# A change to a kernel

A Trainium2 kernel in raw Bass. Each change is traced through the code before it is run; then its result is given, and at the end why.

## The inputs

From the reference program:

~~~python
kernel_name = 'mk_decoder_postln_d1_seqx_r8_ff77a2'
~~~

The reference program's inputs, by name, type and shape:

~~~text
x: float32 [128, 64, 128]
ctx_1024: float32 [128, 64, 128]
L0_attn_W_in: float32 [384, 128]
L0_attn_W_out: float32 [128, 128]
L0_attn_ln_g: float32 [128]
L0_attn_ln_b: float32 [128]
L0_xattn_ln1_g: float32 [128]
L0_xattn_ln1_b: float32 [128]
L0_xattn_ln2_g: float32 [128]
L0_xattn_ln2_b: float32 [128]
L0_xattn_Wq: float32 [128, 1024]
L0_xattn_Wkv: float32 [128, 2048]
L0_xattn_Wo: float32 [1024, 128]
L0_ffn_W1: float32 [8, 128, 512]
L0_ffn_b1: float32 [8, 512]
L0_ffn_W2: float32 [8, 512, 128]
L0_ffn_b2: float32 [8, 128]
L0_ffn_Wg: float32 [128, 8]
L0_ffn_bg: float32 [8]
~~~

## The kernel

This version passes the check below. Parts that the changes do not touch are left out, as marked.

~~~python
import concourse.bass as bass
from concourse import mybir
from contextlib import ExitStack
FFN_ROWS = 256
def ffn_tiles(tokens, experts):
    most = (2 * tokens + experts * (FFN_ROWS - 1)) // FFN_ROWS
    return -(-most // 8) * 8
def decoder_layer(nc, x, ctx_in, w_in, w_out, ln_g, ln_b, ln1_g, ln1_b, ln2_g, ln2_b,
                  w_q, w_kv, w_o, expert_w, w_g, b_g, rot_cos, rot_sin, batch_of, eye,
                  before, expert_ids, region_base, row_ids, tile_ids, x_rows, y_rows, out):
    F32 = mybir.dt.float32
    BF16 = mybir.dt.bfloat16
# ... lines 13 to 17 left out
    B, S, D = x.shape
    P = 128
# ... lines 20 to 37 left out
    TB = T // P
    CAP = N + T
    NF = ffn_tiles(N, E)
    ROW = D + 2
    RING, W_RING = 4, 8
    ZT = 4
    NZ = NT // ZT
    QS_SCALE = 1.0 / HD ** 0.5
    x_t = x.rearrange("(t b) s d -> t (b s) d", b=BT)
    ctx_t = ctx_in.rearrange("(t b) s d -> t (b s) d", b=BT)
    out_z = out.rearrange("(t b) s d -> t (b s) d", b=BT)
    ctx = ExitStack()
    with ctx:
        def sb(name, shape, dt=F32):
            return ctx.enter_context(nc.sbuf_tensor(name, shape, dt))
        def pb(name):
            return ctx.enter_context(nc.psum_tensor(name, [P, 512], F32))
        def sem(name):
            return ctx.enter_context(nc.semaphore(name))
        ident = sb("ident", [P, P])
        cosb = sb("cosb", [P, ROT])
        sinb = sb("sinb", [P, ROT])
        member = sb("member", [P, BT])
        m_half = sb("m_half", [P, ZT])
        gcol = sb("gcol", [P, 1])
        bcol = sb("bcol", [P, 1])
        g_ctx = sb("g_ctx", [P, 1])
# ... lines 65 to 71 stand in the diff
        value_w = sb("value_w", [P, H, D])
        win_raw = sb("win_raw", [P, 3, D])
        wout_raw = sb("wout_raw", [P, D])
        wq_raw = sb("wq_raw", [P, H * HD])
        wkv_raw = sb("wkv_raw", [P, 2 * H * HD])
        wo_raw = sb("wo_raw", [P, H // 2, D])
        wqT = sb("wqT", [P, H // 2, D])
        wkT = sb("wkT", [P, H // 2, D])
        wvT = sb("wvT", [P, H // 2, D])
        X_RING = 4
        x_raw = sb("x_raw", [P, X_RING, D])
        c_raw = sb("c_raw", [P, X_RING, D])
        st_in = sb("st_in", [P, 2, 2, 6])
        mv_in = sb("mv_in", [P, 2, 2, 2])
        ve_in = sb("ve_in", [P, 2, 2])
# ... lines 87 to 93 stand in the diff
        se_qk = sb("se_qk", [P, 2, 2])
        rs_qk = sb("rs_qk", [P, 2, 2])
        turned = sb("turned", [P, 2, 2, ROT])
        kv_prod = sb("kv_prod", [P, 2, D])
        k_pick = sb("k_pick", [P, 2, BT])
        yT = sb("yT", [P, 2, P])
        z1 = sb("z1", [P, 2, D])
        st_z1 = sb("st_z1", [P, 2, 6])
        mv_z1 = sb("mv_z1", [P, 2, 2])
        ve_z1 = sb("ve_z1", [P, 2, 2])
        rs_z1 = sb("rs_z1", [P, 2, 2])
        l_hat = sb("l_hat", [P, 2, D])
        KV_RING = 4
        kv_hi = sb("kv_hi", [P, KV_RING, BT, D], F32R)
        kv_lo = sb("kv_lo", [P, KV_RING, BT, D], F32R)
        kvT = sb("kvT", [P, 4, 4, S])
        lT_hi = sb("lT_hi", [P, 2, 2, P], F32R)
        lT_lo = sb("lT_lo", [P, 2, 2, P], F32R)
        u_sb = sb("u_sb", [P, 2, 2 * BT, H, S])
        tT = sb("tT", [P, 2, H, P])
        z2 = sb("z2", [P, 2, D])
        st_z2 = sb("st_z2", [P, 2, 6])
        mv_z2 = sb("mv_z2", [P, 2, 2])
        ve_z2 = sb("ve_z2", [P, 2, 1])
        rs_z2 = sb("rs_z2", [P, 2, 1])
        neg_max = sb("neg_max", [P, 2, UP])
        probs = sb("probs", [P, 2, UP, P])
# ... lines 121 to 202 left out
        ps_o = pb("ps_o")
# ... lines 204 to 208 left out
        def A_QKV(j):
            return chain_bank(j)[:, 0:3 * D]
        def A_XT(j):
            return chain_bank(j)[:, 384:512]
# ... lines 213 to 216 left out
        def A_O(j):
            return chain_bank(j)[:, 256:384]
        B_XT = ps_b[:, 0:P]
        B_RANK = ps_b[:, 128:128 + E]
        B_GATE = ps_b[:, 144:144 + E]
        KV_BACK = ps_b[:, 256:512]
        F_XT = [ps_o[:, 0:T], ps_a[:, 0:T]]
        F_H = [ps_s, [ps_pT, ps_b]]
        F_Y = [ps_t[:, 0:TB * D], ps_u[:, 0:TB * D]]
        def KVT(j):
            return (ps_pT if 2 <= j < 4 else ps_u)[:, 0:BT * P]
        def U_BANK(n):
            return ps_t if n < 8 and n % 2 else ps_u
        s_norm = sem("s_norm")
        s_rot = sem("s_rot")
        s_lat = sem("s_lat")
        s_gate = sem("s_gate")
        s_place = sem("s_place")
        s_ident = sem("s_ident")
        s_win = sem("s_win")
        s_wq = sem("s_wq")
        s_wkv = sem("s_wkv")
        s_wo = sem("s_wo")
        half_set = sem("half_set")
        win_kept = sem("win_kept")
        prep_ps = sem("prep_ps")
        prep_act = sem("prep_act")
# ... lines 244 to 250 stand in the diff
        t_ps t_done o_ps z2_done z2_stats z2_moments z2_eps z2_rstd x2_done
        x2T_ps x2T_done gate_ps logits_done gexp_done top_done top_at_done den_i_done
# ... lines 253 to 259 stand in the diff
         p_done, pT_ps, pT_hi_done, pT_lo_done, t_ps, t_done, o_ps, z2_done, z2_stats, z2_moments, z2_eps, z2_rstd,
         x2_done, x2T_ps, x2T_done, gate_ps, logits_done, gexp_done,
         top_done, top_at_done, den_i_done, weight_done, atf_done, picked_done, mask_done, seen_done, rows_kept,
         rids_kept, rank_ps, pos_all_done, pos_sel_done, pos_f_done, pos_done, pad_ready, cnt_ps, tab, tab_base,
         tab_ready, f_xT_ps, f_x_upper_done, f_xT_done, f_w_upper_done, f_w1_hi_done, f_w1_lo_done, f_h_ps, f_h_done, f_y_ps, f_yb_done, f_id_done, f_y_done, e_sum_done, e_z_done, e_stats,
         e_moments, e_eps, e_rstd, e_nm_done, e_out_done) = [sem(n) for n in names]
        s_out = [sem("s_out0"), sem("s_out1")]
        x_routed = [sem("x_routed0"), sem("x_routed1")]
        pad_filled = sem("pad_filled")
        f_in = [sem(f"f_in{q}") for q in range(RING)]
        fw_in = [sem(f"fw_in{q}") for q in range(W_RING)]
        y_routed = [sem(f"y_routed{q}") for q in range(RING)]
        e_in = [sem(f"e_in{q}") for q in range(RING)]
        def count(n):
            return max(n, 0) if isinstance(n, int) else n
        def settle(eng):
            eng.nop(nofuse=True)
        LAST = NT + 4
        def periods(eng, period):
            for t in range(LAST + 1):
                period(t, t % 4)
        def turns(n, step, by):
            for i in range(n):
                step(i, i % by)
        def rolled_turns(eng, n, step, by, tail=0):
            for i in range(by):
                step(i, i)
            if n - tail > by:
# ... lines 288 to 292 left out
        def on(t, lag):
            return not isinstance(t, int) or 0 <= t + lag < NT
# ... lines 295 to 300 left out
        banks = [ps_s[0], ps_s[1], ps_pT, ps_b, ps_t]
        BANKS = len(banks)
# ... lines 303 to 313 left out
        def prep_kept(at):
            if at in DVE_JOBS:
                return prep_dve, DVE_JOBS.index(at) + 1
            return prep_act, ACT_JOBS.index(at) + 1
        block = ctx.enter_context(nc.Block())
        @block.sync
        def _(sp):
            def load(j):
                q = j % X_RING
                sp.wait_ge(z1_done, count(j - (X_RING - 1)))
                sp.wait_ge(c_hat_done, count(j - (X_RING - 1)))
# ... lines 325 to 388 left out
        def _(pool):
# ... lines 390 to 401 left out
            def rstd(var, ve, rs, eps, moments, n_moments, eps_done, rstd_done, j):
                pool.wait_ge(moments, n_moments)
                nc.gpsimd.tensor_tensor(ve, var, eps[:, 0:var.shape[-1]], ALU.add).then_inc(eps_done, 1)
                pool.wait_ge(eps_done, j + 1)
                nc.gpsimd.tensor_tensor(rs, ve, m_half[:, 0:rs.shape[-1]], ALU.pow).then_inc(rstd_done, 1)
            def scale(t, k):
                n, sl = t * 4 + k, k % 2
                pool.wait_ge(inv_done, n + 1)
                pool.wait_ge(pT_ps, count(n - 1))
                nc.gpsimd.tensor_tensor(
                    probs_n[:, sl], probs[:, sl],
                    inv_sum[:, sl, :].rearrange("p (u o) -> p u o", o=1).to_broadcast([P, UP, P]),
                    ALU.mult).then_inc(p_done, 1)
            def route(j, q, sl):
                pool.wait_ge(rows_kept, j + 1)
                pool.wait_ge(rids_kept, j + 1)
                pool.wait_ge(weight_done, j + 1)
                pool.wait_ge(pos_done, j + 1)
                settle(pool)
                pool.indirect_dma_start(
                    out=x_rows, out_offset=bass.IndirectOffsetOnAxis(ap=pos_i[:, q, sl:sl + 1].bitcast(U32), axis=0),
                    in_=routed[:, q, sl], in_offset=None, bounds_check=E * CAP - 1,
                    oob_is_err=False).then_inc(x_routed[q], 16)
            def in_rstds(j):
                q = j % 2
                rstd(mv_in[:, q, :, 1], ve_in[:, q], rs_in[:, q], eps_ln, in_moments, 2 * j + 2, in_eps, in_rstd, j)
            def z1_rstds(j):
                q = j % 2
                rstd(mv_z1[:, q, 1:2].to_broadcast([P, 2]), ve_z1[:, q], rs_z1[:, q], eps_x1, z1_moments, j + 1, z1_eps, z1_rstd, j)
# ... lines 431 to 436 stand in the diff
                pool.wait_ge(kvT_ps, count(j - 1))
                nc.gpsimd.tensor_scalar(c_hat[:, q], c_raw[:, j % X_RING], mv_in[:, q, 1, 0:1], rs_in[:, q, 1:2],
                                        ALU.subtract, ALU.mult).then_inc(c_hat_done, 1)
            def latent_hat(j):
                q = j % 2
                pool.wait_ge(z1_rstd, j + 1)
                nc.gpsimd.tensor_scalar(l_hat[:, q], z1[:, q], mv_z1[:, q, 0:1], rs_z1[:, q, 1:2],
                                        ALU.subtract, ALU.mult).then_inc(l_hat_done, 1)
            def period(t, c):
                p = c % 2
                for k in range(UNITS):
                    if k == 0 and on(t, -2):
                        rstd(mv_z2[:, p, 1:2], ve_z2[:, p], rs_z2[:, p], eps_ln, z2_moments, t - 1, z2_eps, z2_rstd, t - 2)
                    if on(t, 0):
                        scale(t, k)
                    if k == 0 and on(t, 5):
                        in_rstds(t + 5)
                    if k == 0 and on(t, 4):
                        z1_rstds(t + 4)
                    if k == 1 and on(t, 5):
# ... lines 457 to 462 stand in the diff
                        route(t - 4, p, 0)
                    if k == 1 and on(t, -5):
                        route(t - 5, 1 - p, 1)
            pool.wait_ge(half_set, 7)
            in_rstds(0)
# ... lines 468 to 474 stand in the diff
            latent_hat(0)
# ... lines 476 to 491 stand in the diff
                pool.wait_ge(f_y_done, TB * (i + 1))
                settle(pool)
                pool.wait_ge(f_id_done, i + 1)
                for b in range(TB):
                    settle(pool)
                    pool.indirect_dma_start(
                        out=y_rows, out_offset=bass.IndirectOffsetOnAxis(ap=f_id[:, q % RING, b:b + 1].bitcast(U32), axis=0),
                        in_=f_y[:, q % RING, b], in_offset=None, bounds_check=2 * N - 1, oob_is_err=False).then_inc(y_routed[q % RING], 16)
            turns(NF, ffn, W_RING)
            def last(g, q):
                if not isinstance(g, int) or g < NZ:
                    pool.wait_ge(e_in[q], (g + (RING - q)) * (16 // RING))
                    pool.wait_ge(e_out_done, count(ZT * g - ZT * (RING - 1)))
                    nc.gpsimd.tensor_tensor(e_z[:, q, 0:ZT // 2], e_y[:, q, 0, 0:ZT // 2], e_y[:, q, 1, 0:ZT // 2],
                                            ALU.add).then_inc(e_sum_done, 1)
                if not isinstance(g, int) or g:
                    o = (q - 1) % RING
                    rstd(e_mv[:, o, :, 1], e_ve[:, o], e_rs[:, o], eps_out, e_moments, ZT * g, e_eps, e_rstd, g - 1)
            turns(NZ, last, RING)
            last(NZ, 0)
        @block.scalar
        def _(act):
            act.dma_start(win_raw[:], w_in.rearrange("(c p) d -> p c d", p=P)).then_inc(s_win, 16)
            act.dma_start(wout_raw[:], w_out).then_inc(s_win, 16)
            act.dma_start(gcol[:], ln_g.rearrange("(p o) -> p o", o=1)).then_inc(s_norm, 16)
            act.dma_start(bcol[:], ln_b.rearrange("(p o) -> p o", o=1)).then_inc(s_norm, 16)
            act.dma_start(cosb[:], rot_cos).then_inc(s_rot, 16)
            act.dma_start(sinb[:], rot_sin).then_inc(s_rot, 16)
            act.dma_start(member[:], batch_of).then_inc(s_rot, 16)
            def keep_prepared(at):
                kind, g, dst = jobs[at]
# ... lines 523 to 529 stand in the diff
                elif kind == "m":
                    nc.scalar.activation(heads_of(g, score_hi[:]), bank[:].rearrange("p (c d) -> p c d", c=4), ACT.Copy,
                                         scale=QS_SCALE).then_inc(prep_act, 1)
                else:
# ... lines 534 to 540 stand in the diff
                act.wait_ge(qkv_ps, j + 1)
                act.wait_ge(sq_done, 2 * j)
                nc.scalar.activation(qkv[:, q], A_QKV(j), ACT.Copy).then_inc(qkv_done, 1)
                for i in range(2):
                    nc.scalar.activation(sq_junk[:, i], A_QKV(j)[:, i * D:(i + 1) * D], ACT.Square,
                                         accum_out=ss_qk[:, q, i:i + 1]).then_inc(sq_done, 1)
            def keep_kvT(j):
                own = j % 4
                act.wait_ge(kvT_ps, j + 1)
                l_part, c_part = (KVT(j)[:, i * P:(i + 1) * P].rearrange("p (b s) -> p b s", b=BT) for i in range(2))
                nc.scalar.activation(kvT[:, own, 0:4:2], l_part, ACT.Identity, scale=g_lat[:, 0:1],
                                     bias=b_lat[:, 0:1]).then_inc(kvT_done, 1)
                nc.scalar.activation(lT_hi[:, own // 2, own % 2], KVT(j)[:, 0:P], ACT.Identity, scale=g_lat[:, 0:1],
                                     bias=b_lat[:, 0:1]).then_inc(kvT_done, 1)
                nc.scalar.activation(kvT[:, own, 1:4:2], c_part, ACT.Identity, scale=g_ctx[:, 0:1],
                                     bias=b_ctx[:, 0:1]).then_inc(kvT_done, 1)
            def keep_rows(j):
                act.wait_ge(kv_ps, j + 1)
                act.wait_ge(t_ps, count(4 * (j - 3)))
                nc.scalar.activation(kv_hi[:, j % KV_RING], KV_BACK.rearrange("p (b d) -> p b d", b=BT),
                                     ACT.Copy).then_inc(kv_hi_done, 1)
            def keep_u(n):
                h, pair = 2 * (n % 8), n // 8 % 2
                act.wait_ge(u_ps, n + 1)
                nc.scalar.activation(u_sb[:, pair, :, h:h + 2, :].rearrange("p n h s -> p h n s"),
                                     U_BANK(n)[:].rearrange("p (h n s) -> p h n s", h=2, s=S), ACT.Copy).then_inc(u_done, 1)
            def exps(t, k):
                n, sl = t * 4 + k, k % 2
# ... lines 569 to 574 left out
            def round_pT(t, k):
# ... lines 576 to 578 left out
                nc.scalar.activation(pT_hi[:, ss], ps_pT[:], ACT.Copy).then_inc(pT_hi_done, 1)
            def keep_t(t, k, p):
# ... lines 581 to 585 left out
                nc.scalar.activation(tT[:, pp, hf * HH:(hf + 1) * HH, b * S:(b + 1) * S],
                                     ps_t[:].rearrange("p (h q) -> p h q", q=S), ACT.Copy).then_inc(t_done, 1)
            def period(t, c):
                p = c % 2
                p3, p2, p1 = (p + 3) % 2, p, (p + 1) % 2
                for k in range(UNITS):
# ... lines 592 to 605 left out
                    if k == 3 and on(t, -2):
                        act.wait_ge(x2T_ps, t - 1)
                        nc.scalar.activation(x2T[:, p], B_XT, ACT.Copy).then_inc(x2T_done, 1)
# ... lines 609 to 617 left out
            act.wait_ge(s_norm, 32)
# ... lines 619 to 660 left out
            def upper_weights(i, q):
                act.wait_ge(f_w_upper_done, i + 1)
                nc.scalar.activation(f_w1_hi[:, q % 2], f_w_upper[:, q % 2], ACT.Copy).then_inc(f_w1_hi_done, 1)
# ... lines 664 to 675 left out
            def last(g, q):
                act.wait_ge(e_nm_done, g + 1)
                act.wait_ge(s_out[q % 2], (g - q % 2) * 8)
                for c in range(ZT):
                    nc.scalar.activation(e_out[:, q % 2, c], e_z[:, q, c], ACT.Identity, scale=e_rs[:, q, c:c + 1],
# ... lines 681 to 687 left out
        def _(dve):
# ... lines 689 to 691 left out
            nc.vector.memset(ones_row[:], 1.0).then_inc(pad_ready, 1)
            nc.vector.memset(seen[:, 0], 0.0).then_inc(seen_done, 1)
            def keep_prepared(at):
                kind, g, dst = jobs[at]
                bank = banks[at % BANKS]
                if kind == "m":
                    dve.wait_ge(prep_act, ACT_JOBS.index(at) + 1)
                    nc.vector.scalar_tensor_tensor(heads_of(g, score_lo[:]), bank[:].rearrange("p (c d) -> p c d", c=4), QS_SCALE,
                                                   heads_of(g, score_hi[:]).bitcast(F32), ALU.mult, ALU.subtract).then_inc(prep_dve, 1)
                    return
                dve.wait_ge(prep_ps, at + 1)
                if kind == "t":
                    nc.vector.tensor_copy(dst, bank[:]).then_inc(prep_dve, 1)
                else:
                    nc.vector.tensor_copy(dst, bank[:].rearrange("p (c d) -> p c d", c=4)).then_inc(prep_dve, 1)
            def in_sums(j):
                dve.wait_ge(x_in[j % X_RING], 16 * (j // X_RING + 1))
                settle(dve)
                nc.vector.bn_stats(st_in[:, j % 2, 0], x_raw[:, j % X_RING]).then_inc(in_stats, 1)
                dve.wait_ge(c_in[j % X_RING], 16 * (j // X_RING + 1))
                settle(dve)
                nc.vector.bn_stats(st_in[:, j % 2, 1], c_raw[:, j % X_RING]).then_inc(in_stats, 1)
            def in_mean(j, i):
                dve.wait_ge(in_stats, 2 * j + i + 1)
                settle(dve)
                nc.vector.bn_aggr(mv_in[:, j % 2, i], st_in[:, j % 2, i]).then_inc(in_moments, 1)
            def in_hats(j):
# ... lines 719 to 724 stand in the diff
                pairs = qk(j).rearrange("p w (i two) -> p w i two", two=2)
                trn = turned[:, j % 2].rearrange("p w (i two) -> p w i two", two=2)
                sn = sinb[:].rearrange("p (o i two) -> p o i two", o=1, two=2)
                dve.wait_ge(qkv_done, j + 1)
                for i in range(2):
                    nc.vector.tensor_tensor(trn[:, :, :, i], pairs[:, :, :, 1 - i],
                                            sn[:, :, :, i].to_broadcast([P, 2, ROT // 2]), ALU.mult).then_inc(rot_turned, 1)
            def rot_cos_part(j):
                dve.wait_ge(rot_turned, 2 * j + 2)
                nc.vector.tensor_tensor(qk(j), qk(j), cosb[:].rearrange("p (o d) -> p o d", o=1).to_broadcast([P, 2, ROT]),
                                        ALU.mult).then_inc(rot_cosed, 1)
            def rot_add(j):
                dve.wait_ge(rot_cosed, j + 1)
                nc.vector.tensor_tensor(qk(j), qk(j), turned[:, j % 2], ALU.add).then_inc(rot_done, 1)
            def pick_keys(j):
                dve.wait_ge(qk_rstd, j + 1)
                nc.vector.tensor_scalar(k_pick[:, j % 2], member[:], rs_qk[:, j % 2, 1:2], None, ALU.mult).then_inc(pick_done, 1)
            def kv_product(j):
                dve.wait_ge(rot_done, j + 1)
                nc.vector.tensor_tensor(kv_prod[:, j % 2], qkv[:, j % 2, D:2 * D], qkv[:, j % 2, 2 * D:3 * D],
                                        ALU.mult).then_inc(kvp_done, 1)
            def scale_queries(j):
                dve.wait_ge(at_ps, j + 1)
                for b in range(BT):
                    nc.vector.tensor_scalar(yT[:, j % 2, b * S:(b + 1) * S], A_QT(j)[:, b * S:(b + 1) * S],
                                            A_AT(j)[:, b:b + 1], None, ALU.mult).then_inc(yT_done, 1)
            def z1_sum(j):
                dve.wait_ge(wo_ps, j + 1)
                dve.wait_ge(qk_rstd, j + 1)
                nc.vector.scalar_tensor_tensor(z1[:, j % 2], A_O(j), rs_qk[:, j % 2, 0:1], x_raw[:, j % X_RING], ALU.mult, ALU.add).then_inc(z1_done, 1)
# ... lines 755 to 762 left out
            def x1_norm(j):
                dve.wait_ge(z1_rstd, j + 1)
                nc.vector.tensor_scalar(rows[:, j % ROWS_RING], z1[:, j % 2], mv_z1[:, j % 2, 0:1], rs_z1[:, j % 2, 0:1],
                                        ALU.subtract, ALU.mult).then_inc(x1_done, 1)
            def rows_low(j):
                dve.wait_ge(kv_hi_done, j + 1)
                nc.vector.tensor_tensor(kv_lo[:, j % KV_RING], KV_BACK.rearrange("p (b d) -> p b d", b=BT),
                                        kv_hi[:, j % KV_RING].bitcast(F32), ALU.subtract).then_inc(kv_lo_done, 1)
            def split_latents(j):
# ... lines 772 to 774 left out
                nc.vector.tensor_tensor(lT_lo[:, pair, l].rearrange("p (b s) -> p b s", s=S), kvT[:, c3, 0:4:2],
                                        lT_hi[:, pair, l].bitcast(F32).rearrange("p (b s) -> p b s", s=S),
                                        ALU.subtract).then_inc(lT_done, 1)
            def period(t, c):
# ... lines 779 to 790 left out
                def keep_pT(k):
                    m, ss = t * 4 + (k - 1), (k - 1) % 2
                    dve.wait_ge(pT_hi_done, m + 1)
                    nc.vector.tensor_tensor(pT_lo[:, ss], ps_pT[:], pT_hi[:, ss].bitcast(F32), ALU.subtract).then_inc(pT_lo_done, 1)
                def z2_sum():
                    dve.wait_ge(o_ps, t - 1)
                    dve.wait_ge(x1_done, t - 1)
                    nc.vector.tensor_tensor(z2[:, p], ps_o[:, 0:D], rows[:, (t - 2) % ROWS_RING], ALU.add).then_inc(z2_done, 1)
# ... lines 799 to 806 left out
                def x2_norm():
                    dve.wait_ge(z2_rstd, t - 1)
                    nc.vector.tensor_scalar(rows[:, (t - 2) % ROWS_RING], z2[:, p], mv_z2[:, p, 0:1], rs_z2[:, p, 0:1],
                                            ALU.subtract, ALU.mult).then_inc(x2_done, 1)
                def gate_logits():
                    dve.wait_ge(gate_ps, t - 2)
                    nc.vector.tensor_tensor(logits[:, p3], B_GATE, bg_sb[:], ALU.add).then_inc(logits_done, 1)
# ... lines 814 to 817 left out
                def gate_shift():
                    dve.wait_ge(top_done, t - 2)
                    nc.vector.tensor_scalar(neg_top[:, p3], top[:, p3, 0:1], -1.0, None, ALU.mult).then_inc(neg_top_done, 1)
# ... lines 821 to 835 left out
                def gate_mask():
                    dve.wait_ge(picked_done, t - 2)
                    nc.vector.tensor_tensor(mask[:, p3], picked[:, p3, 0], picked[:, p3, 1], ALU.add).then_inc(mask_done, 1)
                def seen_add():
                    dve.wait_ge(mask_done, t - 3)
                    dve.wait_ge(rank_ps, t - 4)
                    nc.vector.tensor_tensor(seen[:, 1 - p], seen[:, p], mask[:, p], ALU.add).then_inc(seen_done, 1)
                def route_rows():
                    dve.wait_ge(x_routed[p], (t - (p + 4)) * 16)
                    dve.wait_ge(den_i_done, t - 3)
                    nc.vector.tensor_scalar(routed[:, p, :, D], gexp[:, p], den_i[:, p, 0:1], 2.0,
                                            ALU.mult, ALU.mult).then_inc(weight_done, 1)
# ... lines 848 to 853 left out
                def place_all():
                    dve.wait_ge(rank_ps, t - 3)
                    nc.vector.tensor_tensor(pos_all[:, p], B_RANK, rbase[:], ALU.add).then_inc(pos_all_done, 1)
                def place_picked():
                    dve.wait_ge(pos_all_done, t - 3)
                    nc.vector.tensor_tensor(pos_sel[:, p], picked[:, p], pos_all[:, p:p + 1].to_broadcast([P, 2, E]),
                                            ALU.mult).then_inc(pos_sel_done, 1)
                def place_sum():
                    dve.wait_ge(pos_sel_done, t - 3)
                    nc.vector.tensor_reduce(pos_f[:, p], pos_sel[:, p], axis=AX.X, op=ALU.add).then_inc(pos_f_done, 1)
# ... lines 864 to 885 left out
                if on(t, 4):
                    z1_sum(t + 4)
                if on(t, -4):
                    seen_add()
                if on(t, 4):
                    z1_sums(t + 4)
                if on(t, 4):
                    z1_mean(t + 4)
                if on(t, 0):
                    row_max(1)
                if unit_on(t, -1):
                    keep_pT(0)
                if on(t, -3):
                    gate_logits()
                if on(t, -2):
                    x2_norm()
                if on(t, -3):
                    gate_top()
                if on(t, 5):
                    in_hats(t + 5)
                if on(t, -3):
                    gate_shift()
                if on(t, 0):
                    inverse_sum(1)
                if on(t, 4):
                    x1_norm(t + 4)
                if unit_on(t, 0):
# ... lines 913 to 918 stand in the diff
                    gate_top_at()
                if on(t, 0):
                    inverse_sum(2)
                if on(t, -4):
                    place_all()
                if unit_on(t, 1):
                    keep_pT(2)
                if on(t, 0):
                    row_max(3)
                if on(t, -3):
                    gate_inverse()
                if on(t, 5):
                    rot_turn(t + 5)
                if on(t, -3):
                    gate_ids()
                if on(t, 5):
                    rot_cos_part(t + 5)
                if on(t, -3):
                    gate_picked()
                if on(t, 5):
                    rot_add(t + 5)
                if on(t, 5):
                    pick_keys(t + 5)
                    kv_product(t + 5)
                if on(t, 0):
                    inverse_sum(3)
                if on(t, -4):
                    place_picked()
                if on(t, -4):
                    place_sum()
                if on(t, -3):
                    gate_mask()
                if on(t, -4):
                    place_int()
                if unit_on(t, 2):
                    keep_pT(3)
                if on(t, 5):
                    scale_queries(t + 5)
            def stats(j):
                in_sums(j)
                in_mean(j, 0)
                in_mean(j, 1)
            def rotate(j):
                rot_turn(j)
                rot_cos_part(j)
                rot_add(j)
            def pick(j):
                pick_keys(j)
                kv_product(j)
            def residual(j):
                z1_sum(j)
                z1_sums(j)
                z1_mean(j)
            stats(0)
            stats(1)
# ... lines 974 to 979 stand in the diff
            dve.wait_ge(s_rot, 48)
            rotate(0)
            keep_prepared(5)
            pick(0)
            rotate(1)
            scale_queries(0)
            stats(2)
            pick(1)
            residual(0)
            keep_prepared(7)
            scale_queries(1)
            in_hats(2)
            x1_norm(0)
# ... lines 993 to 1000 stand in the diff
            keep_prepared(10)
            split_latents(0)
            rotate(3)
            scale_queries(2)
            keep_prepared(12)
            split_latents(1)
            keep_prepared(14)
            residual(2)
            pick(3)
            stats(4)
            x1_norm(2)
            scale_queries(3)
            rows_low(0)
# ... lines 1014 to 1019 stand in the diff
            rotate(4)
            x1_norm(3)
            pick(4)
            split_latents(2)
            scale_queries(4)
            periods(dve, period)
            steps = [0]
            def then(ins):
                steps[0] += 1
                ins.then_inc(tab, 1)
                dve.wait_ge(tab, steps[0])
            dve.wait_ge(cnt_ps, 1)
            dve.wait_ge(pad_ready, 5)
            then(nc.vector.tensor_scalar(cnt_up[:], B_RANK[0:1], float(T - 1), None, ALU.add))
            nc.vector.tensor_tensor(pad_f[:], B_RANK[0:1], rbase[0:1], ALU.add).then_inc(tab_base, 1)
            then(nc.vector.tensor_copy(cnt_i[:], cnt_up[:]))
            dve.wait_ge(tab_base, 1)
            nc.vector.tensor_copy(pad_i[:], pad_f[:]).then_inc(tab_ready, 1)
            then(nc.vector.tensor_scalar(nt_i[:], cnt_i[:], T.bit_length() - 1, None, ALU.arith_shift_right))
            then(nc.vector.tensor_copy(nt_f[:], nt_i[:]))
            then(nc.vector.tensor_tensor_scan(cum_nt[:], ones_row[:], nt_f[:], 0.0, ALU.mult, ALU.add))
            over_tiles = lambda ap: ap.rearrange("p (o e) -> p o e", o=1).to_broadcast([1, NF, E])
            then(nc.vector.tensor_tensor(past[:], over_tiles(cum_nt[:]),
                                         tids[:].rearrange("p (i o) -> p i o", o=1).to_broadcast([1, NF, E]), ALU.is_le))
            then(nc.vector.tensor_tensor(past_nt[:], past[:], over_tiles(nt_f[:]), ALU.mult))
            then(nc.vector.tensor_reduce(ex_f[:], past[:], axis=AX.X, op=ALU.add))
            then(nc.vector.tensor_reduce(start_f[:], past_nt[:], axis=AX.X, op=ALU.add))
            then(nc.vector.tensor_scalar(valid_f[:], ex_f[:], E - 0.5, float(T), ALU.is_lt, ALU.mult))
            then(nc.vector.tensor_tensor(blk_f[:], tids[:], start_f[:], ALU.subtract))
            then(nc.vector.tensor_tensor(blk_v[:], blk_f[:], valid_f[:], ALU.mult))
            then(nc.vector.scalar_tensor_tensor(base_f[:], ex_f[:], float(CAP), blk_v[:], ALU.mult, ALU.add))
# ... lines 1051 to 1053 left out
            def rowsT(i, q):
# ... lines 1055 to 1060 left out
                nc.vector.tensor_tensor(f_xT_lo[:, q % 2], F_XT[q % 2], f_x_upper[:, q % 2], ALU.subtract).then_inc(f_xT_done, 1)
            def split_weights(i, q):
# ... lines 1063 to 1068 left out
                nc.vector.tensor_tensor(f_w1_lo[:, q % 2], f_w[q][:, 0:F], f_w_upper[:, q % 2], ALU.subtract).then_inc(f_w1_lo_done, 1)
            def result(i, q):
                dve.wait_ge(f_y_ps, i + 1)
                dve.wait_ge(f_y_done, count(TB * i - TB))
                nc.vector.tensor_tensor(f_yb[:, q % 2], F_Y[q % 2].rearrange("p (b d) -> p b d", d=D),
                                        f_w[q][:, B2_AT:B2_AT + D].rearrange("p (o d) -> p o d", o=1).to_broadcast([P, TB, D]),
                                        ALU.add).then_inc(f_yb_done, 1)
# ... lines 1076 to 1078 left out
                for b in range(TB):
                    nc.vector.scalar_tensor_tensor(f_y[:, q % RING, b], f_yb[:, q % 2, b], f_x[:, q % RING, b, D:D + 1],
                                                   f_x[:, q % RING, b, 0:D], ALU.mult, ALU.add).then_inc(f_y_done, 1)
# ... lines 1082 to 1091 left out
            def last(g, q):
                if not isinstance(g, int) or g < NZ:
# ... lines 1094 to 1096 left out
                    nc.vector.tensor_tensor(e_z[:, q, ZT // 2:ZT], e_y[:, q, 0, ZT // 2:ZT], e_y[:, q, 1, ZT // 2:ZT],
                                            ALU.add).then_inc(e_z_done, 1)
# ... lines 1099 to 1107 left out
                if not isinstance(g, int) or g:
                    o = (q - 1) % RING
                    dve.wait_ge(e_rstd, g)
                    nc.vector.scalar_tensor_tensor(e_nm[:, o], e_mv[:, o, :, 0], -1.0, e_rs[:, o], ALU.mult, ALU.mult).then_inc(e_nm_done, 1)
# ... lines 1112 to 1114 left out
        def _(pe):
            pe.wait_ge(s_ident, 16)
            pe.wait_ge(s_win, 32)
            def prepare(at):
                kind, what, _ = jobs[at]
                bank = banks[at % BANKS]
# ... lines 1121 to 1133 left out
                for c in range(4):
                    o = bank[:, c * P:(c + 1) * P]
# ... lines 1136 to 1178 left out
                b = (k - 2) % 4 // 2
                own = m // 4 % KV_RING
                pe.wait_ge(pT_hi_done, m + 1)
                pe.wait_ge(kv_lo_done, m // 4 + 1)
                pe.wait_ge(t_done, m)
                nc.tensor.matmul(ps_t[:], kv_hi[:, own, b], pT_hi[:, ss], start=True, stop=False)
                nc.tensor.matmul(ps_t[:], kv_lo[:, own, b], pT_hi[:, ss], start=False, stop=False)
                pe.wait_ge(pT_lo_done, m + 1)
                nc.tensor.matmul(ps_t[:], kv_hi[:, own, b], pT_lo[:, ss], start=False, stop=True).then_inc(t_ps, 1)
            def latents_part(n):
                pair = n // 8 % 2
                if n % 4 == 0:
                    tiles = min(n // 4 + 2, NT) if n >= 8 else 2
                    pe.wait_ge(lT_done, tiles)
                    pe.wait_ge(kvT_done, 3 * tiles)
                pe.wait_ge(u_done, n if n >= 8 else count(n - 1))
                l_hi = lT_hi[:, pair].rearrange("p l s -> p (l s)")
                l_lo = lT_lo[:, pair].rearrange("p l s -> p (l s)")
                for j in range(2):
                    h = 2 * (n % 8) + j
                    u = U_BANK(n)[:, j * 2 * P:(j + 1) * 2 * P]
                    nc.tensor.matmul(u, score_hi[:, h], l_hi, start=True, stop=False)
                    nc.tensor.matmul(u, score_hi[:, h], l_lo, start=False, stop=False)
                    last = nc.tensor.matmul(u, score_lo[:, h], l_hi, start=False, stop=True)
                last.then_inc(u_ps, 1)
            def turn_x(j):
                pe.wait_ge(x_hat_done, j + 1)
                pe.wait_ge(z1_done, count(j if j >= FILL else j - 1))
# ... lines 1207 to 1213 stand in the diff
                nc.tensor.transpose(A_QT(j), qkv[:, j % 2, 0:D], ident[:])
                nc.tensor.matmul(A_AT(j), kv_prod[:, j % 2], k_pick[:, j % 2], start=True, stop=True).then_inc(at_ps, 1)
            def project(j):
                pe.wait_ge(yT_done, 2 * j + 2)
                nc.tensor.matmul(A_O(j), yT[:, j % 2], woutT[:], start=True, stop=True).then_inc(wo_ps, 1)
            def turn_latents(j):
                pe.wait_ge(l_hat_done, j + 1)
                pe.wait_ge(c_hat_done, j + 1)
                pe.wait_ge(kvT_done, 3 * j)
                nc.tensor.transpose(KVT(j)[:, 0:P], l_hat[:, j % 2], ident[:])
                last = nc.tensor.transpose(KVT(j)[:, P:2 * P], c_hat[:, j % 2], ident[:])
                last.then_inc(kvT_ps, 1)
            def turn_rows_back(j):
                pe.wait_ge(kv_lo_done, min(j, 2))
                for b in range(BT):
                    last = nc.tensor.transpose(KV_BACK[:, b * D:(b + 1) * D],
                                               kvT[:, j % 4, 2 * b:2 * b + 2].rearrange("p n s -> p (n s)"), ident[:])
                last.then_inc(kv_ps, 1)
            def period(t, c):
                p = c % 2
                p3, p1 = (p + 3) % 2, (p + 1) % 2
                for k in range(UNITS):
                    if on(t, 0):
                        score(t, k, c)
                    if k == 0 and unit_on(t, -2):
                        weigh(t, 0, p)
                    if k and pair_on(t, p):
# ... lines 1241 to 1255 left out
                        if pair_on(t, p):
                            latents_part(4 * t + 8)
                    if k == 2 and on(t, -4):
                        pe.wait_ge(mask_done, t - 3)
                        pe.wait_ge(seen_done, t - 3)
                        pe.wait_ge(logits_done, min(t - 2, NT))
                        pe.wait_ge(kv_lo_done, min(t + 3, NT))
                        nc.tensor.matmul(B_RANK, ones[:], seen[:, p], start=True, stop=False)
                        nc.tensor.matmul(B_RANK, tri_bf[:], mask[:, p], start=False, stop=True).then_inc(rank_ps, 1)
                    if k == 3 and on(t, -2):
                        pe.wait_ge(x2_done, t - 1)
                        pe.wait_ge(pos_all_done, count(t - 3))
                        pe.wait_ge(kv_lo_done, min(t + 3, NT))
                        nc.tensor.transpose(B_XT, rows[:, (t - 2) % ROWS_RING], ident[:]).then_inc(x2T_ps, 1)
                    if k == 2 and on(t, 5):
                        make_qkv(t + 5)
                    if k and unit_on(t, k - 2):
                        weigh(t, k, p)
                    if k == 1 and on(t, 5):
                        turn_x(t + 5)
                    if k == 1 and on(t, 2):
                        pe.wait_ge(logits_done, count(t - 2))
                        turn_rows_back(t + 2)
                    if k == 3 and on(t, 4):
                        pe.wait_ge(u_done, 4 * t + 12)
                        turn_latents(t + 4)
                    if k == 3 and on(t, 5):
                        turn_queries(t + 5)
# ... lines 1284 to 1290 stand in the diff
            prepare(3)
            make_qkv(1)
            prepare(4)
            prepare(5)
            prepare(6)
            turn_queries(0)
            prepare(7)
            turn_queries(1)
            pe.wait_ge(prep_act, 1)
            project(0)
            prepare(8)
            project(1)
            prepare(9)
            turn_x(2)
            make_qkv(2)
            turn_x(3)
            prepare(10)
            turn_latents(0)
            prepare(11)
            make_qkv(3)
            turn_queries(2)
            turn_latents(1)
            prepare(12)
            prepare(13)
            project(2)
            prepare(14)
            turn_queries(3)
            for kept in range(TURNED, len(jobs)):
# ... lines 1319 to 1440 left out
~~~

## The check

Each version is built for the chip and then run in the instruction-level simulator with its race detector on. The run must end, and the outputs must be finite and agree with the reference within bounds. A version can fail by a data race, a semaphore race, a deadlock, NaN or inf, wrong values, a read of memory that it has not written, or a refusal by the build. The simulator fills memory that was never written with NaN and refuses most reads of bytes that still belong to an earlier tile.

## Change 1, to the kernel above

~~~diff
--- before.py
+++ after.py
@@ -65,7 +65,8 @@
         b_ctx = sb("b_ctx", [P, 1])
         g_lat = sb("g_lat", [P, 1])
         b_lat = sb("b_lat", [P, 1])
-        winT = sb("winT", [P, 3 * D])
+        winT_hi = sb("winT_hi", [P, 3 * D], F32R)
+        winT_lo = sb("winT_lo", [P, 3 * D], F32R)
         woutT = sb("woutT", [P, D])
         score_hi = sb("score_hi", [P, H, D], F32R)
         score_lo = sb("score_lo", [P, H, D], F32R)
@@ -87,7 +88,9 @@
         rs_in = sb("rs_in", [P, 2, 2])
         x_hat = sb("x_hat", [P, 2, D])
         c_hat = sb("c_hat", [P, 2, D])
-        xnT = sb("xnT", [P, 2, D])
+        xn_full = sb("xn_full", [P, 2, D])
+        xnT_hi = sb("xnT_hi", [P, 2, D], F32R)
+        xnT_lo = sb("xnT_lo", [P, 2, D], F32R)
         qkv = sb("qkv", [P, 2, 3 * D])
         sq_junk = sb("sq_junk", [P, 2, D])
         ss_qk = sb("ss_qk", [P, 2, 2])
@@ -244,7 +247,7 @@
         prep_dve = sem("prep_dve")
         x_in = [sem(f"x_in{q}") for q in range(X_RING)]
         c_in = [sem(f"c_in{q}") for q in range(X_RING)]
-        names = """in_stats in_moments in_eps in_rstd x_hat_done c_hat_done xT_ps xnT_done qkv_ps qkv_done sq_done
+        names = """in_stats in_moments in_eps in_rstd x_hat_done c_hat_done xT_ps xnT_done xn_full_done xnT_lo_done qkv_ps qkv_done sq_done
         qk_eps qk_rstd rot_turned rot_cosed rot_done kvp_done pick_done at_ps yT_done wo_ps
         neg_top_done g_lat_set kv_ps z1_done z1_stats z1_moments z1_eps z1_rstd x1_done l_hat_done
         kv_hi_done kv_lo_done kvT_ps kvT_done lT_done u_ps u_done s_ps max_done exp_done inv_done p_done pT_ps pT_hi_done pT_lo_done
@@ -253,7 +256,7 @@
         weight_done atf_done picked_done mask_done seen_done rows_kept rids_kept rank_ps pos_all_done pos_sel_done pos_f_done
         pos_done pad_ready cnt_ps tab tab_base tab_ready f_xT_ps f_x_upper_done f_xT_done f_w_upper_done f_w1_hi_done f_w1_lo_done f_h_ps f_h_done f_y_ps f_yb_done f_id_done f_y_done
         e_sum_done e_z_done e_stats e_moments e_eps e_rstd e_nm_done e_out_done""".split()
-        (in_stats, in_moments, in_eps, in_rstd, x_hat_done, c_hat_done, xT_ps, xnT_done, qkv_ps, qkv_done, sq_done,
+        (in_stats, in_moments, in_eps, in_rstd, x_hat_done, c_hat_done, xT_ps, xnT_done, xn_full_done, xnT_lo_done, qkv_ps, qkv_done, sq_done,
          qk_eps, qk_rstd, rot_turned, rot_cosed, rot_done, kvp_done, pick_done, at_ps, yT_done, wo_ps,
          neg_top_done, g_lat_set, kv_ps, z1_done, z1_stats, z1_moments, z1_eps, z1_rstd, x1_done, l_hat_done,
          kv_hi_done, kv_lo_done, kvT_ps, kvT_done, lT_done, u_ps, u_done, s_ps, max_done, exp_done, inv_done,
@@ -431,6 +434,11 @@
             def qk_rstds(j):
                 q = j % 2
                 rstd(ss_qk[:, q], se_qk[:, q], rs_qk[:, q], eps_l2, sq_done, 2 * j + 2, qk_eps, qk_rstd, j)
+            def x_low(j):
+                q = j % 2
+                pool.wait_ge(xn_full_done, j + 1)
+                pool.wait_ge(xnT_done, j + 1)
+                nc.gpsimd.tensor_tensor(xnT_lo[:, q], xn_full[:, q], xnT_hi[:, q].bitcast(F32), ALU.subtract).then_inc(xnT_lo_done, 1)
             def ctx_hat(j):
                 q = j % 2
                 pool.wait_ge(in_rstd, j + 1)
@@ -457,6 +465,8 @@
                         ctx_hat(t + 5)
                     if k == 1 and on(t, 4):
                         latent_hat(t + 4)
+                    if k == 1 and on(t, 5):
+                        x_low(t + 5)
                     if k == 2 and on(t, 5):
                         qk_rstds(t + 5)
                     if k == 3 and on(t, -4):
@@ -468,7 +478,9 @@
             in_rstds(1)
             ctx_hat(0)
             ctx_hat(1)
+            x_low(0)
             qk_rstds(0)
+            x_low(1)
             qk_rstds(1)
             in_rstds(2)
             z1_rstds(0)
@@ -476,16 +488,19 @@
             z1_rstds(1)
             latent_hat(1)
             in_rstds(3)
+            x_low(2)
             qk_rstds(2)
             ctx_hat(2)
             ctx_hat(3)
             z1_rstds(2)
+            x_low(3)
             qk_rstds(3)
             latent_hat(2)
             in_rstds(4)
             z1_rstds(3)
             latent_hat(3)
             ctx_hat(4)
+            x_low(4)
             qk_rstds(4)
             periods(pool, period)
             def ffn(i, q):
@@ -523,7 +538,7 @@
                 bank = banks[at % BANKS]
                 act.wait_ge(prep_ps, at + 1)
                 if kind == "in":
-                    nc.scalar.activation(winT[:], bank[:, 0:3 * D], ACT.Copy).then_inc(win_kept, 1)
+                    nc.scalar.activation(winT_hi[:], bank[:, 0:3 * D], ACT.Copy).then_inc(win_kept, 1)
                     nc.scalar.activation(woutT[:], bank[:, 3 * D:4 * D], ACT.Copy, scale=0.5).then_inc(prep_act, 1)
                 elif kind == "t":
                     nc.scalar.activation(dst, bank[:], ACT.Copy).then_inc(prep_act, 1)
@@ -534,7 +549,7 @@
                     nc.scalar.activation(dst, bank[:].rearrange("p (c d) -> p c d", c=4), ACT.Copy).then_inc(prep_act, 1)
             def x_turned(j):
                 act.wait_ge(xT_ps, j + 1)
-                nc.scalar.activation(xnT[:, j % 2], A_XT(j), ACT.Identity, scale=gcol[:, 0:1],
+                nc.scalar.activation(xnT_hi[:, j % 2], A_XT(j), ACT.Identity, scale=gcol[:, 0:1],
                                      bias=bcol[:, 0:1]).then_inc(xnT_done, 1)
             def keep_qkv(j):
                 q = j % 2
@@ -719,6 +734,10 @@
                 dve.wait_ge(in_rstd, j + 1)
                 nc.vector.tensor_scalar(x_hat[:, j % 2], x_raw[:, j % X_RING], mv_in[:, j % 2, 0, 0:1], rs_in[:, j % 2, 0:1],
                                         ALU.subtract, ALU.mult).then_inc(x_hat_done, 1)
+            def x_full(j):
+                dve.wait_ge(xnT_done, j + 1)
+                nc.vector.tensor_scalar(xn_full[:, j % 2], A_XT(j), gcol[:, 0:1], bcol[:, 0:1],
+                                        ALU.mult, ALU.add).then_inc(xn_full_done, 1)
             def qk(j):
                 return qkv[:, j % 2, 0:2 * D].rearrange("p (w d) -> p w d", w=2)[:, :, 0:ROT]
             def rot_turn(j):
@@ -913,6 +932,8 @@
                     keep_pT(1)
                 if on(t, 0):
                     row_max(2)
+                if on(t, 5):
+                    x_full(t + 5)
                 if on(t, 2):
                     rows_low(t + 2)
                 if on(t, -3):
@@ -974,6 +995,11 @@
             in_hats(0)
             keep_prepared(1)
             in_hats(1)
+            dve.wait_ge(s_norm, 32)
+            x_full(0)
+            dve.wait_ge(prep_act, 1)
+            nc.vector.tensor_tensor(winT_lo[:], banks[0][:, 0:3 * D], winT_hi[:].bitcast(F32), ALU.subtract).then_inc(win_kept, 1)
+            x_full(1)
             dve.wait_ge(s_lat, 64)
             nc.vector.tensor_scalar(g_lat[:], g_lat[:], (1 + EPS_LN) ** -0.5, None, ALU.mult).then_inc(g_lat_set, 1)
             keep_prepared(3)
@@ -993,8 +1019,10 @@
             residual(1)
             keep_prepared(8)
             stats(3)
+            x_full(2)
             x1_norm(1)
             in_hats(3)
+            x_full(3)
             rotate(2)
             keep_prepared(9)
             pick(2)
@@ -1014,6 +1042,7 @@
             in_hats(4)
             residual(3)
             rows_low(1)
+            x_full(4)
             dve.wait_ge(s_gate, 32)
             dve.wait_ge(s_place, 64)
             nc.vector.tensor_copy(tri_bf[:], tri[:]).then_inc(pad_ready, 1)
@@ -1207,7 +1236,10 @@
                 nc.tensor.transpose(A_XT(j), x_hat[:, j % 2], ident[:]).then_inc(xT_ps, 1)
             def make_qkv(j):
                 pe.wait_ge(xnT_done, j + 1)
-                nc.tensor.matmul(A_QKV(j), xnT[:, j % 2], winT[:], start=True, stop=True).then_inc(qkv_ps, 1)
+                nc.tensor.matmul(A_QKV(j), xnT_hi[:, j % 2], winT_hi[:], start=True, stop=False)
+                nc.tensor.matmul(A_QKV(j), xnT_hi[:, j % 2], winT_lo[:], start=False, stop=False)
+                pe.wait_ge(xnT_lo_done, j + 1)
+                nc.tensor.matmul(A_QKV(j), xnT_lo[:, j % 2], winT_hi[:], start=False, stop=True).then_inc(qkv_ps, 1)
             def turn_queries(j):
                 pe.wait_ge(kvp_done, j + 1)
                 pe.wait_ge(pick_done, j + 1)
@@ -1284,7 +1316,7 @@
             prepare(0)
             turn_x(0)
             prepare(1)
-            pe.wait_ge(win_kept, 1)
+            pe.wait_ge(win_kept, 2)
             make_qkv(0)
             prepare(2)
             turn_x(1)
~~~

### Trace

**Step 1. The hunks in order.**
- SBUF: `winT` becomes `winT_hi` and `winT_lo`, both F32R `[P, 3*D]`.
- SBUF: `xnT` becomes `xn_full`, `xnT_hi` and `xnT_lo`, each with two slots.
- Semaphores: `xn_full_done` and `xnT_lo_done` are added at the same place in the name string and in the tuple.
- Pool: new `x_low(j)` waits on `xn_full_done` and `xnT_done`, then writes `xnT_lo`.
- Pool period: `x_low(t+5)` is added at k == 1, after `latent_hat(t+4)`.
- Pool prologue: `x_low(0..4)` is added, each just before `qk_rstds` of the same index.
- ACT: writes `winT_hi` and `xnT_hi` in place of the old names.
- DVE: new `x_full(j)` reads `A_XT(j)` in PSUM. It has calls in the period and the prologue. `winT_lo` is formed from `banks[0]`, with a second increment of `win_kept`.
- PE: `make_qkv` becomes three matmuls, with a wait on `xnT_lo_done` before the third. The wait on `win_kept` goes from 1 to 2.

**Step 2. Operands and first writers.** `x_low` has SBUF operands only, so GpSimd never touches PSUM. `x_full` and the `winT_lo` subtract have one PSUM tensor input each. `gcol` and `bcol` are covered on DVE by `dve.wait_ge(s_norm, 32)`, and only two transfers count on `s_norm`. The matmul pairs are F32R on both sides, like `kv_hi` with `pT_hi`. SBUF growth per partition is 1536 bytes for the weights and 2048 for the activations, 3584 in all at D = 128. The total cannot be formed from the printed lines.

**Step 3. Is `winT_lo` safe, and can `win_kept` reach 2?** ACT writes `winT_hi` (`win_kept` 1), then `woutT` (`prep_act` 1). DVE waits `prep_act` 1, subtracts, and makes `win_kept` 2. PE passes `pe.wait_ge(win_kept, 2)` only after both. `prepare(5)` reuses `banks[0]`, but it stands behind that wait in PE's stream. The wait of 2 closes the first question; the second is closed by the increments of ACT and DVE, which need only PE work ahead of that wait.

**Step 4. Trip j = 0.** PE issues `prepare(0)`, `turn_x(0)`, `prepare(1)`, the `win_kept` wait and `make_qkv(0)`. DVE runs `x_full(0)` before the `winT_lo` subtract, so its read of the chain bank precedes `win_kept` 2. Pool reaches `x_low(0)` behind `ctx_hat(0)` and `ctx_hat(1)`, whose `kvT_ps` waits are `count(-1)` = 0 and `count(0)` = 0. `xnT_lo_done` becomes 1 and the third matmul goes.

**Step 5. Trip j = 1.** PE order is `turn_x(1)`, `prepare(3)`, `make_qkv(1)`. Pool order is `qk_rstds(0)`, `x_low(1)`. `qk_rstds(0)` needs `sq_done` 2, which follows from `make_qkv(0)`, already issued. No cycle appears here.
A second question is whether `x_full(1)` is ordered against the first matmul of `make_qkv(1)`. Both wait on `xnT_done` 2 and both touch `chain_bank(1)`: DVE reads columns 384:512 and PE writes 0:384. The wait on `xnT_lo_done` comes only after two matmuls have been issued. The Trainium skill's PSUM page says a TensorE write and a VectorE read in the same bank and quadrant at once collide, even at disjoint columns. No printed line orders this pair. Whether they overlap depends on how long `prepare(3)` keeps PE busy, so this is a possible bank conflict.

**Step 6. Trip j = 2.** PE order is `prepare(8)`, `project(1)`, `prepare(9)`, `turn_x(2)`, `make_qkv(2)`. The third matmul needs `xnT_lo_done` 3, from `x_low(2)`. Before it on Pool stand:
- `z1_rstds(1)` needs `z1_moments` 2, from `residual(1)`, whose `wo_ps` 2 comes from `project(1)`, already issued.
- `in_rstds(3)` needs `in_moments` 8, from `stats(3)`, which precedes `x_full(2)` on DVE.

Both are reachable, so `make_qkv(2)` completes.

**Step 7. Trip j = 3.** PE order after `make_qkv(2)` is `turn_x(3)`, `prepare(10)`, `turn_latents(0)`, `prepare(11)`, `make_qkv(3)`, `turn_queries(2)`, `turn_latents(1)`, `prepare(12)`, `prepare(13)`, `project(2)`.
`make_qkv(3)` now holds `pe.wait_ge(xnT_lo_done, j + 1)`, a wait for 4. Only the fourth `x_low`, namely `x_low(3)`, brings that value.
Pool order after `x_low(2)` is `qk_rstds(2)`, `ctx_hat(2)`, `ctx_hat(3)`, `z1_rstds(2)`, `x_low(3)`.
- `ctx_hat(2)` waits `kvT_ps` 1. `turn_latents(0)` supplies it before `make_qkv(3)`.
- `ctx_hat(3)` runs `pool.wait_ge(kvT_ps, count(j - 1))`, a wait for 2. The value 2 comes from the second `last.then_inc(kvT_ps, 1)`, in `turn_latents(1)`, which PE reaches only after `make_qkv(3)`.

So PE waits for Pool's `x_low(3)`, Pool is held at `ctx_hat(3)`, and that needs PE's `turn_latents(1)`.

**Step 8. Can something break the cycle?** Could `kvT_ps` reach 2 elsewhere? Its only printed increment is in `turn_latents`, and the PE prologue from `prepare(0)` through `project(2)` is printed without a gap. Could Pool pass over its wait? Each engine has a single instruction stream, and a wait holds what follows it. The old `make_qkv(3)` waited only on `xnT_done`, fed by ACT, so no Pool dependence existed.
A second loop lies behind the first. `z1_rstds(2)` waits `z1_moments` 3, from `residual(2)`, whose `z1_sum(2)` waits `wo_ps` 3, from `project(2)`. That too stands after `make_qkv(3)` on PE and before `x_low(3)` on Pool.

**Step 9. Remaining places.** Slot reuse of `xnT_hi` and `xnT_lo` looks sound: `turn_x(j+2)` follows `make_qkv(j)` on PE, which has waited for `x_low(j)`. In the period with t >= 4, PE's `kv_lo_done` wait of t+3 before `B_RANK` implies `rows_low(t+2)`, which DVE issues after `x_full(t+5)`. The chain bank is therefore ordered there. For t = 0 to 3 no printed line does this. The left-out ACT prologue cannot change the PE and Pool cycle.

**Step 10. Weighing.** Two faults stand. The unordered `x_full(1)` read against `make_qkv(1)` comes earlier, but its conflict depends on timing and on how same-bank disjoint columns are judged. The cycle at j = 3 holds on every schedule: `xnT_lo_done` 4 needs `kvT_ps` 2, and `kvT_ps` 2 needs the PE instruction behind that wait. The forecast is a hang in the prologue.

Verdict before the run: it deadlocks (chance of passing: 2 in 100).

### Result

The version failed with a data race.

~~~text
PsumBankConflict: PSUM bank conflict (core 0): PE WRITE(ps_o) and the earlier DVE READ(ps_o) both use PSUM bank 5, partitions 0-31, and nothing orders them: the earlier instruction is DVE instruction #19 and engine PE is only synchronized with DVE instructions through #18.
Prior Instruction I-11290 : DVE TensorScalarPtr wait:S[xnT_done]>=2 out=[dt.float32@xn_full_set+128:[[256, 128], [1, 128]]] in=[dt.float32@ps_o_set+384:[[512, 128], [1, 128]], dt.float32@gcol_set:[[1, 128], [1, 1]], dt.float32@bcol_set:[[1, 128], [1, 1]]] op0=AluOpType.mult reverse0=False op1=AluOpType.add reverse1=False apply_transpose=False is_tensor_scalar_addr=False is_scalar_tensor_tensor=False is_tensor_tensor_scan=False negate_second_output=False  update:S[xn_full_done]++1
Current Instruction I-20856 :  PE Matmult wait:S[xnT_done]>=2 out=[dt.float32@ps_o_set:[[512, 128], [1, 384]]] in=[dt.float32r@winT_hi_set:[[384, 128], [1, 384]], dt.float32r@xnT_hi_set+128:[[256, 128], [1, 128]]] start_tensor_calc=True stop_tensor_calc=False tile_size=(128, 128) tile_position=(0, 0) 
~~~

## Trying a fix

Step 5 found it: I-11290 is `x_full(1)`, reading `ps_o` from +384, and I-20856 is the first matmul of `make_qkv(1)`, both released by `xnT_done>=2`. PE knows DVE through #18, not #19. A wait on `xn_full_done` is owed; step 7's Pool cycle needs reordering too.

~~~diff
--- before.py
+++ after.py
@@ -492,7 +492,7 @@
             qk_rstds(2)
             ctx_hat(2)
+            x_low(3)
             ctx_hat(3)
             z1_rstds(2)
-            x_low(3)
             qk_rstds(3)
             latent_hat(2)
@@ -500,6 +500,6 @@
             z1_rstds(3)
             latent_hat(3)
+            x_low(4)
             ctx_hat(4)
-            x_low(4)
             qk_rstds(4)
             periods(pool, period)
@@ -1237,4 +1237,5 @@
             def make_qkv(j):
                 pe.wait_ge(xnT_done, j + 1)
+                pe.wait_ge(xn_full_done, j + 1)
                 nc.tensor.matmul(A_QKV(j), xnT_hi[:, j % 2], winT_hi[:], start=True, stop=False)
                 nc.tensor.matmul(A_QKV(j), xnT_hi[:, j % 2], winT_lo[:], start=False, stop=False)
~~~

The new PE wait puts every `x_full(j)` before the first write of `make_qkv(j)`. It adds no cycle, since the later `xnT_lo_done` wait already implied it. `x_low(3)` now precedes both Pool waits that need PE work behind `make_qkv(3)`, and `x_low(4)` no longer waits for `kvT_ps` 3. The left-out PE and ACT prologue lines remain the risk: `x_full(4)` stands behind `residual(3)` and `rows_low(1)`, so a second cycle is possible. Chance of passing: 72 in 100.

The patched version passed the check.

The run confirms that the pair is ordered and that the whole version ends with values in bounds; it was not run on a chip. The patch cures the race and gives up the overlap of the first two matmuls with `x_full(j)`. The kept `xnT_done` wait is now redundant, since `x_full(j)` waits for it. No run tested either `x_low` move alone. The need to move `x_low(3)` rests on the printed code. Whether `x_low(4)` had to move cannot be told from it, because the PE prologue lines that place `make_qkv(4)` and `turn_latents(2)` are left out. The forecast's possible second cycle did not appear.

## Why change 1 failed

The rule comes from the check's report and from the Trainium skill's PSUM page: two engines in one bank and quadrant must be ordered, even at disjoint columns. In the kernel before the change only ACT read `A_XT(j)`, and the `xnT_done` wait ordered that read.

A chip would be exposed too. By that page an overlap raises `PSUM_COLLISION` and can corrupt the read. Whether these two overlap in time was not run.

The trace in hindsight. Step 5's suspicion was right. Step 10 then discounted it: "its conflict depends on timing and on how same-bank disjoint columns are judged". Neither is a reason to rank it second. The check looks for an ordering, and step 5 had found none, so the report does not need an overlap. The skill's PSUM page, cited in step 5 itself, already settles disjoint columns. `make_qkv(1)` also comes before `make_qkv(3)` in PE's stream, so the race is met first. Step 5's remark that overlap depends on `prepare(3)` bears on a chip only.

The cycle of steps 7 and 8 agrees with the printed lines. One supporting sentence in step 8 is too strong: it says that for the old `make_qkv(3)` "no Pool dependence existed". Its `xnT_done` 4 needs `turn_x(3)`, which waits for `x_hat_done` 4 from `in_hats(3)`, and that needs `in_rstd` 4 from Pool's `in_rstds(3)`. That dependence made no cycle, because `in_rstds(3)` stands before `ctx_hat(3)` on Pool. The hang was never seen in a run. The patched version does not have it, since it puts `x_low(3)` ahead of `ctx_hat(3)` and `z1_rstds(2)`. The trips t = 0 to 3 left open in step 9 are closed by the new wait on `xn_full_done`. The byte counts in step 2 hold.

To carry over. When a change adds an engine's access to a PSUM bank, check that it is ordered against every other engine's accesses to that bank and quadrant. For a new reader, the next TensorE write there must be ordered after the read before its first matmul, by a wait on the reader's own semaphore or on one that is raised only after the read. An unordered pair counts as certain for a race detector and ranks ahead of a hang that lies later in the stream.
